# A change to a kernel

A Trainium2 kernel in raw Bass. Each change is traced through the code before it is run; then its result is given, and at the end why.

## The inputs

From the reference program:

~~~python
kernel_name = 'mk_prb_d1_jaxref_r8_7e4c6c'
~~~

The reference program's inputs, by name, type and shape:

~~~text
L0_attn_hidden_states: float32 [4, 1024, 128]
L0_attn_Wq: float32 [1024, 128]
L0_attn_Wk: float32 [1024, 128]
L0_attn_Wv: float32 [1024, 128]
L0_attn_Wa: float32 [16, 128]
L0_attn_ba: float32 [16]
L0_attn_Wb: float32 [16, 128]
L0_attn_bb: float32 [16]
L0_attn_conv_q_w: float32 [1024, 1, 4]
L0_attn_conv_q_b: float32 [1024]
L0_attn_conv_k_w: float32 [1024, 1, 4]
L0_attn_conv_k_b: float32 [1024]
L0_attn_conv_v_w: float32 [1024, 1, 4]
L0_attn_conv_v_b: float32 [1024]
L0_attn_Wg: float32 [1024, 128]
L0_attn_bg: float32 [1024]
L0_attn_Wo: float32 [128, 1024]
L0_ffn_gate_w: float32 [128, 8]
L0_ffn_gate_b: float32 [8]
L0_ffn_w1: float32 [8, 128, 512]
L0_ffn_b1: float32 [8, 512]
L0_ffn_w2: float32 [8, 512, 128]
L0_ffn_b2: float32 [8, 128]
~~~

## The kernel

This version passes the check below. Parts that the changes do not touch are left out, as marked.

~~~python
from contextlib import ExitStack
import concourse.bass as bass
from concourse import mybir
F32 = mybir.dt.float32
ALU = mybir.AluOpType
ACT = mybir.ActivationFunctionType
AX = mybir.AxisListType
B, T, D = 4, 1024, 128
H, DH = 16, 64
C = H * DH
TAPS = 4
E, FF = 8, 512
P = 128
S = B * T
NT = S // P
GT = 512 // P
NG = NT // GT
HP = C // P
KF = FF // P
CAPACITY = int(1.25 * S / E)
LN_EPS = 1e-5
NORM_EPS = 1e-12
CLIP = 5.0
# ... lines 24 to 29 stand in the diff
    def on(self, ins):
        ins.then_inc(self.sem, self.step)
        self.n += self.step
# ... lines 33 to 44 stand in the diff
        gate_w = sb("gate_w", [P, E])
        gate_b = sb("gate_b", [1, E])
        ones = sb("ones", [P, P])
# ... lines 48 to 54 left out
        prob = sb("prob", [P, NT, E])
# ... lines 56 to 58 left out
        chosen = sb("chosen", [P, NT, E])
        count = sb("count", [P, NT, E])
        total = sb("total", [P, NT, E])
        before = sb("before", [P, NT, E])
        x_in, small_in, ab_out = sem("x_in"), sem("small_in"), sem("ab_out")
        consts, var_ready, std_ready = sem("consts"), sem("var_ready"), sem("std_ready")
        xn_ready, xT_ps, xT_ready = sem("xn_ready"), sem("xT_ps"), sem("xT_ready")
        logit_ps, logit_max, prob_ready = sem("logit_ps"), sem("logit_max"), sem("prob_ready")
# ... lines 67 to 72 stand in the diff
        block = c2.enter_context(nc.Block())
        x_tiles = x.rearrange("b (n p) d -> p (b n) d", p=P)
        @block.sync
        def _(sp):
            for g in range(NG):
                sp.dma_start(res[:, g * GT:(g + 1) * GT, :], x_tiles[:, g * GT:(g + 1) * GT, :]).then_inc(x_in, 16)
                sp.wait_ge(x_in, 16 * (g + 1))
            sp.dma_start(gate_w[:], dram["gate_w"]).then_inc(small_in, 16)
            sp.dma_start(gate_b[:], dram["gate_b"].rearrange("(a e) -> a e", a=1)).then_inc(small_in, 16)
            sp.dma_start(w_ab[:, 0:H], dram["WaT"]).then_inc(small_in, 16)
            sp.dma_start(w_ab[:, H:2 * H], dram["WbT"]).then_inc(small_in, 16)
            sp.dma_start(b_ab[0:H, :], dram["ba"].rearrange("(h a) -> h a", a=1)).then_inc(small_in, 16)
# ... lines 85 to 90 stand in the diff
        @block.gpsimd
        def _(pool):
            chain = Tally(pool_chain)
            chain.on(nc.gpsimd.memset(ident[:], 0.0))
            chain.on(nc.gpsimd.memset(upto[:], 1.0))
            nc.gpsimd.memset(ones[:], 1.0).then_inc(consts, 1)
            chain.wait(pool)
            nc.gpsimd.affine_select(out=ident[:], in_=ident[:], compare_op=ALU.not_equal, fill=1.0, base=0,
                                    pattern=[[-1, P]], channel_multiplier=1).then_inc(consts, 1)
# ... lines 100 to 105 stand in the diff
            for n in range(NT):
                if n % GT == 0:
                    dve.wait_ge(x_in, 16 * (n // GT + 1))
                chain.on(nc.vector.bn_stats(stats[:, n, :], res[:, n, :]))
# ... lines 110 to 113 left out
            nc.vector.tensor_scalar(rstd[:], meanvar[:, :, 1], LN_EPS, None, ALU.add).then_inc(var_ready, 1)
# ... lines 115 to 117 left out
            for n in range(NT):
                nc.vector.tensor_scalar(xn[:, n, :], res[:, n, :], meanvar[:, n, 0:1], rstd[:, n:n + 1],
                                        ALU.subtract, ALU.mult).then_inc(xn_ready, 1)
            dve.wait_ge(gate_ps, 1)
            for i in range(2):
                half = slice(i * NT // 2, (i + 1) * NT // 2)
# ... lines 124 to 126 left out
                nc.vector.tensor_tensor(decay_x[:, half, :], raw, softplus[:, half, :], ALU.subtract).then_inc(clamped, 1)
# ... lines 128 to 154 left out
            nc.vector.tensor_scalar(chosen[:], place[:].rearrange("p e n -> p n e"), 1.5, None,
                                    ALU.is_lt).then_inc(chosen_ready, 1)
# ... lines 157 to 166 left out
            chain.on(nc.vector.tensor_copy(total[:], ps[7][:, NT * E:2 * NT * E].rearrange("p (n e) -> p n e", e=E)))
            chain.on(nc.vector.memset(before[:, 0, :], 0.0))
            chain.wait(dve)
            for n in range(1, NT):
                chain.on(nc.vector.tensor_tensor(before[:, n, :], before[:, n - 1, :], total[:, n - 1, :], ALU.add))
# ... lines 172 to 180 stand in the diff
            act.wait_ge(var_ready, 1)
            nc.scalar.activation(rstd[:], rstd[:], ACT.Sqrt).then_inc(std_ready, 1)
            for g in range(NG):
                act.wait_ge(xT_ps, g + 1)
                nc.scalar.activation(xT[:, g * 512:(g + 1) * 512], ps[g % 4][:], ACT.Copy).then_inc(xT_ready, 1)
            act.wait_ge(clamped, 2)
            for i in range(2):
                half = slice(i * NT // 2, (i + 1) * NT // 2)
# ... lines 189 to 193 left out
            nc.scalar.activation(softplus[:], softplus[:], ACT.Ln, bias=1.0).then_inc(softplus_ready, 1)
# ... lines 195 to 197 left out
            nc.scalar.activation(prob[:], prob[:], ACT.Exp).then_inc(prob_ready, 1)
            for g in range(NG):
                act.wait_ge(ab_ps, g + 1)
                nc.scalar.activation(ab[:, g * 512:(g + 1) * 512], ps[4 + g % 2][0:2 * H, :], ACT.Sigmoid,
                                     bias=b_ab[:]).then_inc(ab_ready, 1)
        @block.tensor
        def _(pe):
# ... lines 205 to 213 left out
            for n in range(NT):
                if n % GT == 0:
                    pe.wait_ge(xT_ready, n // GT + 1)
# ... lines 217 to 220 left out
            pe.wait_ge(xT_ready, NG)
# ... lines 222 to 229 left out
            for g in range(NG):
                if g >= 2:
                    pe.wait_ge(ab_ready, g - 1)
                nc.tensor.matmul(ps[4 + g % 2][0:2 * H, :], w_ab[:], xT[:, g * 512:(g + 1) * 512],
                                 start=True, stop=True).then_inc(ab_ps, 1)
            pe.wait_ge(chosen_ready, 1)
# ... lines 236 to 289 stand in the diff
    with ExitStack() as c2:
        def sb(name, shape):
            return c2.enter_context(nc.sbuf_tensor(name, shape, F32))
        sem = lambda name: ctx.enter_context(nc.semaphore(name))
        w = sb("w_qkv", [P, 3, P])
        taps = sb("taps", [P, HP, 3, TAPS])
        bias = sb("conv_bias", [P, HP, 3])
# ... lines 297 to 301 left out
        w_in, taps_in = [sem(f"w_in{a}") for a in range(3)], sem("taps_in")
        proj_ps, pre_ready, conv_ready = sem("proj_ps"), sem("pre_ready"), sem("conv_ready")
        conv_chain, qkv_ready = sem("conv_chain"), sem("qkv_ready")
        stored = [sem(f"stored{i}") for i in range(NBUF)]
        taps_now, bias_ready, first_tap, pads, apart = sem("taps_now"), sem("bias_ready"), sem("first_tap"), sem("pads"), sem("apart")
        block = c2.enter_context(nc.Block())
        names = ("q", "k", "v")
        @block.sync
        def _(sp):
            with nc.allow_non_contiguous_dma("taps and biases are small"):
                for a, name in enumerate(names):
                    sp.dma_start(taps[:, :, a, :], dram["conv_%s_w" % name].rearrange("(h p) o k -> p h (o k)", p=P)).then_inc(taps_in, 16)
                    sp.dma_start(bias[:, :, a], dram["conv_%s_b" % name].rearrange("(h p) -> p h", p=P)).then_inc(taps_in, 16)
            with nc.sync.Fori(0, HP) as hp:
                for i in range(STEPS):
                    a, b = divmod(i, B)
                    sp.wait_ge(qkv_ready, hp * STEPS + i + 1 + 2)
                    sp.dma_start(dram["qkv"][a, bass.ts(hp, P), b * T:(b + 1) * T], act_out[:, i % NBUF, :]).then_inc(stored[i % NBUF], 16)
            for i in range(NBUF):
                sp.wait_ge(stored[i], HP * (STEPS // NBUF) * 16 + 16)
        @block.gpsimd
        def _(pool):
            pool.sem_inc(proj_ps, 2 * STEPS)
            with nc.gpsimd.Fori(0, HP) as hp:
                for a, name in enumerate(names):
                    pool.wait_ge(proj_ps, hp * (2 * STEPS) + 2 * B * (a + 1))
                    pool.sem_inc(apart, 1)
                    pool.dma_start(w[:, a, :], dram["W%sT" % name][:, bass.ts(hp, P)]).then_inc(w_in[a], 16)
        @block.tensor
        def _(pe):
            pe.sem_inc(pre_ready, 4)
            with nc.tensor.Fori(0, HP) as hp:
                for i in range(STEPS):
                    a, b = divmod(i, B)
                    if b == 0:
                        pe.wait_ge(w_in[a], hp * 16 + 16)
                    pe.wait_ge(pre_ready, hp * (2 * STEPS) + 2 * i + 2)
                    for half in range(2):
                        ins = nc.tensor.matmul(ps[4 * (i % 2) + half][:], w[:, a, :],
                                               xT[:, b * T + half * 512:b * T + (half + 1) * 512], start=True, stop=True)
                        ins.then_inc(proj_ps, 1)
        @block.scalar
        def _(act):
# ... lines 345 to 348 left out
            with nc.scalar.Fori(0, HP) as hp:
                for i in range(STEPS + 1):
# ... lines 351 to 361 left out
                    if i:
# ... lines 363 to 365 left out
                        act.wait_ge(stored[o % NBUF], (hp * (STEPS // NBUF) + o // NBUF) * 16 + 16)
                        nc.scalar.activation(act_out[:, o % NBUF, :], conv[:, o % 2, :], ACT.Silu,
                                             bias=bias_now[:, o // B:o // B + 1]).then_inc(qkv_ready, 1)
        @block.vector
        def _(dve):
# ... lines 371 to 373 left out
            with nc.vector.Fori(0, HP) as hp:
                dve.wait_ge(conv_ready, hp * STEPS + 2)
                nc.vector.tensor_copy(tap_now[:], taps[:, bass.ds(hp, 1), :, :].rearrange("p o a k -> p (o a) k")).then_inc(taps_now, 1)
                for i in range(STEPS):
                    a = i // B
                    dve.wait_ge(first_tap, hp * STEPS + i + 1)
                    for j in range(1, TAPS):
                        if i == 0 and j == TAPS - 1:
                            dve.wait_ge(qkv_ready, hp * STEPS + 2)
                            nc.vector.tensor_copy(bias_now[:], bias[:, bass.ds(hp, 1), :].rearrange("p o a -> p (o a)")).then_inc(bias_ready, 1)
                        if j > 1:
                            dve.wait_ge(conv_chain, hp * (STEPS * (TAPS - 2)) + i * (TAPS - 2) + j - 1)
                        nc.vector.scalar_tensor_tensor(out=conv[:, i % 2, :], in0=pre[:, i % 2, j:j + T],
# ... lines 387 to 393 stand in the diff
    W = 32
# ... lines 395 to 402 stand in the diff
               diag_out=2 * 16 * R, diag_in=16, inv_chain=2 * (W - 1) + 1, inv_ready=1, inv_out=32, ring_in0=16 * R * CH // 2,
# ... lines 404 to 411 stand in the diff
        sems = {name: ctx.enter_context(nc.semaphore("c_" + name)) for name in PER}
        sem = lambda name: ctx.enter_context(nc.semaphore(name))
# ... lines 414 to 430 left out
        prod = sb("x_prod", [P, W, W])
        ring = sb("ring", [P, 2, 2, M4, P])
# ... lines 433 to 443 stand in the diff
        st_g = sb("st_g", [P, 2, P])
        r = sb("r", [P, M4, DH])
# ... lines 446 to 449 left out
        ones = sb("ones2", [P, P])
        free = prod[:].rearrange("p a b -> p (a b)")
        scr = xb[:, 1, :, :].rearrange("p s t -> p (s t)")[:, 0:512]
        setup, setup2, setup3, fin, fin_ps = sem("c_setup"), sem("c_setup2"), sem("c_setup3"), sem("c_fin"), sem("c_fin_ps")
        apart = sem("c_apart")
        push_ps, push_rows_ready, push_out, span_in, span_chain = [
            sem(n) for n in ("c_push_ps", "c_push_rows", "c_push_out", "c_span_in", "c_span_chain")]
        log_decay, beta, neg_cumlog = gates
        block = c2.enter_context(nc.Block())
# ... lines 459 to 469 left out
        class At:
            def __init__(self, eng, n):
                self.eng, self.n = eng, n
            def wait(self, name, count):
                self.eng.wait_ge(sems[name], self.n * PER[name] + (PER[name] + count))
                if self.eng is nc.sync:
                    self.apart()
            def apart(self):
                self.eng.sem_inc(apart, 1)
            def inc(self, ins, name, by=1):
                ins.then_inc(sems[name], by)
# ... lines 481 to 483 left out
        def _(sp):
            for name in PER:
                sp.sem_inc(sems[name], PER[name])
            with units(nc.sync) as hp:
                with nc.sync.Fori(0, 2) as bp:
                    e = At(sp, hp * 2 + bp)
                    rows, cols = bass.ts(hp, P), bass.ts(bp, 2 * T)
                    e.wait("qk_ps", 0)
# ... lines 492 to 500 stand in the diff
                        for i in range(R):
                            d = slice(i * W, (i + 1) * W)
# ... lines 503 to 518 left out
            sp.wait_ge(sems["y_out"], (UNITS + 1) * 32)
            sp.wait_ge(push_rows_ready, NG)
# ... lines 521 to 523 left out
            for half in range(2):
                past = BACK if half else 0
                for b in range(B):
                    rows = slice((half * B + b) * H, (half * B + b + 1) * H)
# ... lines 528 to 531 left out
        def _(pe):
            pe.wait_ge(setup, 7)
            pe.wait_ge(setup3, 2)
            mm = nc.tensor.matmul
            def front(e):
# ... lines 537 to 547 left out
                for c in range(CH + 1):
                    if c < CH:
                        e.wait("gam_ready", c - 2)
# ... lines 551 to 554 left out
                    if c >= 1:
                        e.wait("g_ready", c)
                        e.inc(mm(cum_ps[(c - 1) % 3], ident_bf[:], mask_bf[:], start=False, stop=True, skip_group_check=True), "mask_ps")
                        o = c - 1
                        e.wait("m_ready", o - 1)
# ... lines 560 to 590 stand in the diff
                e.wait("m32_ready", c + 1)
                e.wait("ring_in%d" % (c % 2), 16 * R * (c // 2 + 1))
                e.wait("w32_ready", c)
                for m in range(M4):
                    last = mm(ps[0][:, m * P:(m + 1) * P], m32[:, c % 2, m, :], ring[:, c % 2, 1, m, :], start=True, stop=True)
# ... lines 596 to 637 left out
            def chain_s(e, c):
                e.wait("uc_ready", c + 1)
                e.wait("y_ready", c)
# ... lines 641 to 644 left out
            def chain_y(e, c):
                e.wait("s_ready", c + 1)
                e.wait("p_ready", c + 1)
                for b in range(2):
                    mm(ps[6][:, b * P:(b + 1) * P], st[:, c % 2, b, :], qg[:, c, b, :], start=True, stop=False, skip_group_check=True)
                    for h in range(2):
                        m = 2 * b + h
                        last = mm(ps[6][heads[h], b * P:(b + 1) * P], u[:, m, :], pT[:, c % 2, m, :], start=False, stop=True,
                                  skip_group_check=True)
                e.inc(last, "y_ps")
            with units(nc.tensor) as hp:
# ... lines 656 to 662 stand in the diff
                    ahead_d(e, 0)
                    for c in range(CH):
                        chain_z0(e, c)
# ... lines 666 to 676 left out
            for n in range(NT):
                if n == 0:
                    pe.wait_ge(sems["push_ready"], UNITS + 1)
                    pe.wait_ge(sems["s_ready"], (UNITS + 1) * CH)
                    pe.wait_ge(sems["y_ready"], (UNITS + 1) * CH)
# ... lines 682 to 687 left out
        def _(act):
            fn = nc.scalar.activation
            act.wait_ge(setup, 7)
            with units(nc.scalar) as hp:
                with nc.scalar.Fori(0, 2) as bp:
# ... lines 693 to 705 left out
                    for c in range(CH + 1):
# ... lines 707 to 717 left out
                        e.wait("mask_ps", c)
                        for m in range(M4):
# ... lines 720 to 736 stand in the diff
                        for i in (0, 64):
                            last = fn(m32[i:i + 32, c % 2, :, i + 32:i + 64], neg_m[i:i + 32, of(c), i + 32:i + 64], ACT.Copy)
# ... lines 739 to 776 left out
        def _(pool):
# ... lines 778 to 813 left out
        def _(dve):
# ... lines 815 to 819 left out
            with units(nc.vector) as hp:
                with nc.vector.Fori(0, 2) as bp:
# ... lines 822 to 824 left out
                    def link(ins):
                        n[0] += 1
                        e.inc(ins, "vec_chain")
                        e.wait("vec_chain", n[0])
                    e.wait("m_ready", 0)
                    e.wait("gam_ready", 0)
                    for dst, src in ((la, log_decay), (bt, beta), (ng, neg_cumlog)):
# ... lines 832 to 842 stand in the diff
                        e.wait("kv_tok", c + 1)
                        e.inc(d.tensor_reduce(kmax[:, of(c)], tok[:, c, 0, :, :].rearrange("p b (h j) -> p (b h) j", h=2), AX.X, ALU.max,
# ... lines 845 to 854 left out
                    for c in range(CH):
                        e.wait("kk_ps", c + 1)
                        e.wait("gam_ready", c + 1)
# ... lines 858 to 868 left out
                    for s in range(W - 2, -1, -1):
                        w = W - 1 - s
                        e.inc(d.tensor_tensor(prod[:, 0:w, 0:w], xb[:, 1, s + 1:W, s + 1:W],
                                              diag[:, s:s + 1, s + 1:W].broadcast_to([P, w, w]), ALU.mult), "inv_chain")
                        i += 1
                        e.wait("inv_chain", i)
                        e.inc(d.tensor_reduce(xb[:, 1, s + 1:W, s], prod[:, 0:w, 0:w], AX.X, ALU.add), "inv_chain")
# ... lines 876 to 889 stand in the diff
                        e.inc(d.tensor_tensor(by_bh(pT[:, c % 2, :, :]), qk_pair, by_bh(gam[:, of(c), :]), ALU.mult), "p_ready")
                    def inverse(c):
                        e.wait("x32_ps", c + 1)
                        e.wait("z_ps", c - 1)
# ... lines 894 to 900 left out
                    e.wait("inv_chain", i + 1)
# ... lines 902 to 904 left out
                    for c in range(CH):
                        e.wait("z0_ps", c + 1)
                        e.wait("z_ps", c)
# ... lines 908 to 937 left out
                    e.inc(d.tensor_tensor(view, by_cbh(umax), by_cbh(kmax), ALU.mult), "push_ready")
# ... lines 939 to 949 left out
            push_now, keep = span[:, 0, :], span[:, 1, :]
            keep_next = xb[:, 0, :, :].rearrange("p s t -> p (s t)")[:, 0:W2]
            back = 1
            while back < BACK:
# ... lines 954 to 959 left out
                keep, keep_next = keep_next, keep
# ... lines 961 to 973 left out
def replay(nc, ctx, dram, tag=""):
    HALF = DH // 2
    TB = 32
    NB = T // TB
    G = B * H
    with ExitStack() as c2:
        def sb(name, shape):
            return c2.enter_context(nc.sbuf_tensor(name + tag, shape, F32))
        sem = lambda name: ctx.enter_context(nc.semaphore(name + tag))
# ... lines 983 to 996 left out
        y_out = [sem(f"y_out{i}") for i in range(2)]
        y_ready, chain_s, state_ready, qprod_ready = sem("y_ready"), sem("step_chain"), sem("state_ready"), sem("qprod_ready")
        LOADS = 2 * B * 3
        block = c2.enter_context(nc.Block())
        rows = lambda half, b: slice(half * G + b * H, half * G + (b + 1) * H)
        @block.sync
        def _(sp):
# ... lines 1004 to 1020 left out
        def _(pe):
            pe.nop()
        @block.gpsimd
        def _(pool):
            with nc.gpsimd.Fori(0, NB // 2) as it:
                for t in range(2 * TB):
                    par, tt = divmod(t, TB)
                    pool.wait_ge(state_ready, it * (2 * TB) + t + 1)
                    nc.gpsimd.tensor_tensor(qprod[:, t % 2, :, :], state[:],
                                            qk[:, par, 0, :, tt:tt + 1].rearrange("p j o -> p o j").broadcast_to([P, HALF, DH]),
                                            ALU.mult).then_inc(qprod_ready, 1)
        @block.scalar
        def _(act):
            with nc.scalar.Fori(0, NB // 2) as it:
                for par in range(2):
                    act.wait_ge(norm_sq, it * 2 + par + 1)
                    nc.scalar.activation(norm[:], norm[:], ACT.Sqrt).then_inc(norm_root, 1)
                    act.wait_ge(y_ready, it * 2 + par + 1 + 2)
                    for half in range(2):
                        for b in range(B):
                            tok = bass.ds(it * (2 * TB) + (b * T + par * TB), TB)
                            act.dma_start(dram["yT"][:, tok].rearrange("(h g i) t -> g h i t", h=H, g=2)[half],
                                          y[rows(half, b), par, :, :]).then_inc(y_out[par], 16)
            for par in range(2):
                act.wait_ge(y_out[par], NB // 2 * 2 * B * 16 + 16)
# ... lines 1046 to 1099 left out
def gate_and_output(nc, ctx, ps, xT, res, dram, out):
    with ExitStack() as c2:
        def sb(name, shape):
            return c2.enter_context(nc.sbuf_tensor(name, shape, F32))
        sem = lambda name: ctx.enter_context(nc.semaphore(name))
# ... lines 1105 to 1109 left out
        w_in, g_ps, g_ready = sem("wgo_in"), sem("g_ps"), sem("g_ready")
        y_in = [sem(f"y_in{i}") for i in range(2)]
        gated, o_ps, o_ready, o_out = sem("gated"), sem("o_ps"), sem("o_ready"), sem("o_out")
        block = c2.enter_context(nc.Block())
        out_tiles = out.rearrange("b (n p) d -> p (b n) d", p=P)
        @block.sync
        def _(sp):
            sp.dma_start(wg[:], dram["WgT"]).then_inc(w_in, 16)
            sp.dma_start(wo[:], dram["WoT"].rearrange("(h p) d -> p h d", p=P)).then_inc(w_in, 16)
            with nc.allow_non_contiguous_dma("bg is small"):
                sp.dma_start(bg[:], dram["bg"].rearrange("(h p) -> p h", p=P)).then_inc(w_in, 16)
            for g in range(NG):
                if g >= 2:
                    sp.wait_ge(gated, (g - 1) * HP)
                sp.dma_start(yt[:, g % 2, :, :], dram["yT"][:, g * 512:(g + 1) * 512].rearrange("(h p) t -> p h t", p=P)).then_inc(y_in[g % 2], 16)
        @block.gpsimd
        def _(pool):
            for g in range(NG):
                pool.wait_ge(o_ready, g + 1)
                pool.dma_start(out_tiles[:, g * GT:(g + 1) * GT, :], res[:, g * GT:(g + 1) * GT, :]).then_inc(o_out, 16)
            pool.wait_ge(o_out, 16 * NG)
        @block.tensor
        def _(pe):
            pe.wait_ge(w_in, 48)
            for g in range(NG + 1):
                if g < NG:
                    for hp in range(HP):
                        u = g * HP + hp
                        if u >= 4:
                            pe.wait_ge(g_ready, u - 3)
                        nc.tensor.matmul(ps[u % 4][:], wg[:, hp * P:(hp + 1) * P], xT[:, g * 512:(g + 1) * 512],
                                         start=True, stop=True).then_inc(g_ps, 1)
                if g >= 1:
                    o = g - 1
                    pe.wait_ge(gated, (o + 1) * HP)
                    if o >= 2:
                        pe.wait_ge(o_ready, o - 1)
                    for j in range(GT):
                        for hp in range(HP):
                            last = nc.tensor.matmul(ps[4 + o % 2][:, j * P:(j + 1) * P], gate[:, o % 2, hp, j * P:(j + 1) * P],
                                                    wo[:, hp, :], start=(hp == 0), stop=(hp == HP - 1))
                    last.then_inc(o_ps, 1)
        @block.scalar
        def _(act):
            act.wait_ge(w_in, 48)
            for g in range(NG):
                if g >= 2:
                    act.wait_ge(o_ps, g - 1)
                for hp in range(HP):
                    u = g * HP + hp
                    act.wait_ge(g_ps, u + 1)
                    nc.scalar.activation(gate[:, g % 2, hp, :], ps[u % 4][:], ACT.Silu, bias=bg[:, hp:hp + 1]).then_inc(g_ready, 1)
        @block.vector
        def _(dve):
            for g in range(NG):
                dve.wait_ge(y_in[g % 2], (g // 2 + 1) * 16)
                for hp in range(HP):
                    dve.wait_ge(g_ready, g * HP + hp + 1)
                    nc.vector.tensor_tensor(gate[:, g % 2, hp, :], gate[:, g % 2, hp, :], yt[:, g % 2, hp, :],
                                            ALU.mult).then_inc(gated, 1)
                dve.wait_ge(o_ps, g + 1)
                rows = res[:, g * GT:(g + 1) * GT, :]
                nc.vector.tensor_tensor(rows, rows, ps[4 + g % 2][:].rearrange("p (j d) -> p j d", d=D),
                                        ALU.add).then_inc(o_ready, 1)
def build(nc, x, dram, out):
    dram["push"] = nc.dram_tensor("push_scratch", (H, S), F32, kind="Internal").ap()
    with ExitStack() as ctx:
        PS = ctx.enter_context(nc.psum_tensor("PS", [P, 8, 512], F32))
# ... lines 1178 to 1192 stand in the diff
                replay(nc, ctx, dram)
        gate_and_output(nc, ctx, ps, xT, res, dram, out)
# ... lines 1195 to 1207 left out
    arrays, dram = {}, {}
# ... lines 1209 to 1211 left out
        dram[name] = nc.dram_tensor("in_" + name, a.shape, mybir.dt.from_np(a.dtype), kind="ExternalInput").ap()
# ... lines 1213 to 1221 left out
~~~

## The check

Each version is built for the chip and then run in the instruction-level simulator with its race detector on. The run must end, and the outputs must be finite and agree with the reference within bounds. A version can fail by a data race, a semaphore race, a deadlock, NaN or inf, wrong values, a read of memory that it has not written, or a refusal by the build. The simulator fills memory that was never written with NaN and refuses most reads of bytes that still belong to an earlier tile.

## Change 1, to the kernel above

~~~diff
--- before.py
+++ after.py
@@ -24,6 +24,8 @@
 SAFE = 4.9
 BACK = 32
 FALLBACK = True
+ROWS = E * CAPACITY
+FAR = 1 << 20
 class Tally:
     def __init__(self, sem, base=0, step=1):
         self.sem, self.base, self.step, self.n = sem, base, step, 0
@@ -33,12 +35,17 @@
         return self.n
     def wait(self, eng, n=None):
         eng.wait_ge(self.sem, self.base + (self.n if n is None else n))
-def norm_and_route(nc, ctx, ps, x, xT, res, wte, ident, gates, dram):
+def norm_and_route(nc, ctx, ps, x, xT, res, route, ident, gates, dram):
     def sb(name, shape):
         return c2.enter_context(nc.sbuf_tensor(name, shape, F32))
     with ExitStack() as c2:
         sem = lambda name: ctx.enter_context(nc.semaphore(name))
-        xn = sb("xn", [P, NT, D])
+        xn = route["xn"]
+        wte = sb("wte", [P, NT, E])
+        eoff = sb("eoff", [P, E])
+        zero = sb("zero", [P, CAPACITY])
+        slot = sb("slot", [P, 2, NT])
+        away = sb("away", [P, 2, NT])
         stats = sb("stats", [P, NT, 6])
         meanvar = sb("meanvar", [P, NT, 2])
         rstd = sb("rstd", [P, NT])
@@ -67,6 +74,7 @@
         ab_ps, ab_ready = sem("ab_ps"), sem("ab_ready")
         chosen_ready, count_ps, dve_chain = sem("chosen_ready"), sem("count_ps"), sem("dve_chain")
         pool_chain = sem("pool_chain")
+        zeroed, buf_clear = sem("zeroed"), sem("buf_clear")
         gate_ps, clamped, exp_ready, softplus_ready, logs_ready, cumlog_ps = [
             sem(n) for n in ("gate_ps", "clamped", "exp_ready", "softplus_ready", "logs_ready", "cumlog_ps")]
         log_decay, beta, neg_cumlog = gates
@@ -85,6 +93,11 @@
             sp.dma_start(b_ab[H:2 * H, :], dram["bb"].rearrange("(h a) -> h a", a=1)).then_inc(small_in, 16)
             sp.dma_start(b_ab_row[:, 0:H], dram["ba"].rearrange("(a h) -> a h", a=1)).then_inc(small_in, 16)
             sp.dma_start(b_ab_row[:, H:2 * H], dram["bb"].rearrange("(a h) -> a h", a=1)).then_inc(small_in, 16)
+            sp.wait_ge(zeroed, 1)
+            for e in range(E):
+                sp.dma_start(dram["moe_in"][e * CAPACITY:(e + 1) * CAPACITY, :].rearrange("(p r) d -> p (r d)", p=P),
+                             zero[:]).then_inc(buf_clear, 16)
+            sp.wait_ge(buf_clear, 16 * E)
             sp.wait_ge(ab_ready, NG)
             sp.dma_start(dram["ab"], ab[:]).then_inc(ab_out, 16)
             sp.wait_ge(ab_out, 16)
@@ -100,6 +113,9 @@
             nc.gpsimd.affine_select(out=upto[:], in_=upto[:], compare_op=ALU.is_ge, fill=0.0, base=0,
                                     pattern=[[1, P]], channel_multiplier=-1).then_inc(consts, 1)
             nc.gpsimd.memset(beats[:], 0.0).then_inc(consts, 1)
+            nc.gpsimd.memset(zero[:], 0.0).then_inc(zeroed, 1)
+            for e in range(E):
+                nc.gpsimd.memset(eoff[:, e:e + 1], float(e * CAPACITY)).then_inc(zeroed, 1)
         @block.vector
         def _(dve):
             chain = Tally(dve_chain)
@@ -172,9 +188,35 @@
                 chain.wait(dve)
             chain.on(nc.vector.tensor_tensor(count[:], count[:], before[:], ALU.add))
             chain.wait(dve)
-            chain.on(nc.vector.tensor_scalar(count[:], count[:], float(CAPACITY) + 0.5, None, ALU.is_lt))
-            chain.wait(dve)
-            chain.on(nc.vector.tensor_tensor(wte[:], prob[:], count[:], ALU.mult))
+            keep, spot, mine = total, before, chosen
+            by_e = lambda t: t.unsqueeze(2).broadcast_to([P, NT, E])
+            chain.on(nc.vector.tensor_scalar(keep[:], count[:], float(CAPACITY) + 0.5, None, ALU.is_lt))
+            chain.wait(dve)
+            dve.wait_ge(zeroed, 1 + E)
+            chain.on(nc.vector.tensor_tensor(keep[:], keep[:], chosen[:], ALU.mult))
+            chain.on(nc.vector.tensor_tensor(count[:], count[:], eoff[:].unsqueeze(1).broadcast_to([P, NT, E]), ALU.add))
+            chain.wait(dve)
+            chain.on(nc.vector.tensor_tensor(wte[:], prob[:], keep[:], ALU.mult))
+            chain.on(nc.vector.tensor_tensor(spot[:], count[:], keep[:], ALU.mult))
+            chain.wait(dve)
+            chain.on(nc.vector.tensor_reduce(slot[:, 0, :], spot[:], AX.X, ALU.max))
+            chain.on(nc.vector.tensor_reduce(slot[:, 1, :], spot[:], AX.X, ALU.add))
+            chain.wait(dve)
+            chain.on(nc.vector.tensor_tensor(slot[:, 1, :], slot[:, 1, :], slot[:, 0, :], ALU.subtract))
+            for i, same in enumerate((ALU.is_equal, ALU.is_lt)):
+                chain.on(nc.vector.tensor_tensor(mine[:], spot[:], by_e(slot[:, 0, :]), same))
+                chain.wait(dve)
+                chain.on(nc.vector.tensor_tensor(mine[:], mine[:], wte[:], ALU.mult))
+                chain.wait(dve)
+                chain.on(nc.vector.tensor_reduce(route["share"][:, i, :], mine[:], AX.X, ALU.add))
+                chain.wait(dve)
+            chain.on(nc.vector.tensor_scalar(away[:], slot[:], 0.5, float(FAR), ALU.is_lt, ALU.mult))
+            chain.on(nc.vector.tensor_scalar(slot[:], slot[:], -1.0, None, ALU.add))
+            chain.wait(dve)
+            chain.on(nc.vector.tensor_tensor(away[:], away[:], slot[:], ALU.add))
+            chain.on(nc.vector.tensor_scalar(route["fetch"][:], slot[:], 0.0, None, ALU.max))
+            chain.wait(dve)
+            chain.on(nc.vector.tensor_copy(route["put"][:], away[:]))
             chain.wait(dve)
         @block.scalar
         def _(act):
@@ -236,54 +278,138 @@
             flat = chosen[:].rearrange("p n e -> p (n e)")
             nc.tensor.matmul(ps[7][:, 0:NT * E], upto[:], flat, start=True, stop=True)
             nc.tensor.matmul(ps[7][:, NT * E:2 * NT * E], ones[:], flat, start=True, stop=True).then_inc(count_ps, 1)
-def expert_biases(nc, ctx, ps, res, wte, b1, ident, dram):
+def experts(nc, ctx, PS, ps, res, route, ident, dram):
+    CT = CAPACITY // P
+    HALF = CAPACITY // 2
     with ExitStack() as c2:
         def sb(name, shape):
             return c2.enter_context(nc.sbuf_tensor(name, shape, F32))
         sem = lambda name: ctx.enter_context(nc.semaphore(name))
-        b1_rows = sb("b1_rows", [E * KF, P])
-        b2 = sb("b2", [E, D])
-        wteT = sb("wteT", [E, S])
-        b_in, setup_ps, setup_ready = sem("b_in"), sem("setup_ps"), sem("setup_ready")
-        bias_ps, bias_added = sem("bias_ps"), sem("bias_added")
+        xn = route["xn"]
+        w1, w2 = sb("w1", [P, E, FF]), sb("w2", [P, E, KF, D])
+        b1_rows, b1 = sb("b1_rows", [E * KF, P]), sb("b1", [P, E * KF])
+        b2 = sb("b2", [1, E * D])
+        ones = sb("one_row", [1, P])
+        rows_in = sb("rows_in", [P, 2, CT, D])
+        xeT = sb("xeT", [P, 2, CAPACITY])
+        hidden = sb("hidden", [P, 2, KF, CAPACITY])
+        rows_out = sb("rows_out", [P, 2, CT, D])
+        back = sb("back", [P, 2, NT, D])
+        w_in, put_done, one_ready = sem("moe_w_in"), sem("put_done"), sem("one_ready")
+        xe_in = [sem("xe_in%d" % i) for i in range(2)]
+        b1_ps, b1_ready = sem("b1_ps"), sem("b1_ready")
+        xe_ps, xe_ready, h_ps, h_ready, o_ps, o_ready = [
+            sem(n) for n in ("xe_ps", "xe_ready", "h_ps", "h_ready", "oe_ps", "oe_ready")]
+        stored = [sem("oe_stored%d" % i) for i in range(2)]
+        fetched, first_added = [sem("fetched%d" % i) for i in range(NG)], sem("first_added")
         block = c2.enter_context(nc.Block())
+        rows_of = lambda t, e: t[e * CAPACITY:(e + 1) * CAPACITY, :].rearrange("(j p) d -> p j d", p=P)
         @block.sync
         def _(sp):
-            sp.dma_start(b1_rows[:], dram["b1"].rearrange("e (k f) -> (e k) f", f=P)).then_inc(b_in, 16)
-            sp.dma_start(b2[:], dram["b2"]).then_inc(b_in, 16)
+            sp.dma_start(b1_rows[:], dram["b1"].rearrange("e (k f) -> (e k) f", f=P)).then_inc(w_in, 16)
+            sp.dma_start(b2[:], dram["b2"].rearrange("(a e) d -> a (e d)", a=1)).then_inc(w_in, 16)
+            sp.dma_start(w1[:], dram["w1"].rearrange("e d f -> d e f")).then_inc(w_in, 16)
+            sp.dma_start(w2[:], dram["w2"].rearrange("e (k f) d -> f e k d", f=P)).then_inc(w_in, 16)
+            sp.wait_ge(put_done, 2 * NT * 16)
+            for e in range(E):
+                if e >= 2:
+                    sp.wait_ge(xe_ps, e - 1)
+                sp.dma_start(rows_in[:, e % 2, :, :], rows_of(dram["moe_in"], e)).then_inc(xe_in[e % 2], 16)
+                if e >= 1:
+                    sp.wait_ge(o_ready, e)
+                    sp.dma_start(rows_of(dram["moe_out"], e - 1), rows_out[:, (e - 1) % 2, :, :]).then_inc(stored[(e - 1) % 2], 16)
+            sp.wait_ge(o_ready, E)
+            sp.dma_start(rows_of(dram["moe_out"], E - 1), rows_out[:, (E - 1) % 2, :, :]).then_inc(stored[(E - 1) % 2], 16)
+        @block.gpsimd
+        def _(pool):
+            nc.gpsimd.memset(ones[:], 1.0).then_inc(one_ready, 1)
+            for n in range(NT):
+                for i in range(2):
+                    pool.indirect_dma_start(dram["moe_in"], bass.IndirectOffsetOnAxis(ap=route["put"][:, i, n:n + 1], axis=0),
+                                            xn[:, n, :], None, bounds_check=ROWS - 1, oob_is_err=False).then_inc(put_done, 16)
+            for i in range(2):
+                pool.wait_ge(stored[i], 16 * E // 2)
+            for n in range(NT):
+                for i in range(2):
+                    pool.indirect_dma_start(back[:, i, n, :], None, dram["moe_out"],
+                                            bass.IndirectOffsetOnAxis(ap=route["fetch"][:, i, n:n + 1], axis=0)).then_inc(fetched[n // GT], 16)
         @block.tensor
         def _(pe):
-            pe.wait_ge(b_in, 32)
-            nc.tensor.transpose(ps[0][:, 0:E * KF], b1_rows[:], ident[0:E * KF, 0:E * KF]).then_inc(setup_ps, 1)
-            for g in range(NG):
-                if g >= 2:
-                    pe.wait_ge(setup_ready, g)
-                for j in range(GT):
-                    last = nc.tensor.transpose(ps[1 + g % 2][0:E, j * P:(j + 1) * P], wte[:, g * GT + j, :], ident[:])
-                last.then_inc(setup_ps, 1)
-            for g in range(NG):
-                pe.wait_ge(setup_ready, g + 2)
-                if g >= 2:
-                    pe.wait_ge(bias_added, g - 1)
-                for j in range(GT):
-                    n = g * GT + j
-                    last = nc.tensor.matmul(ps[6 + g % 2][:, j * P:(j + 1) * P], wteT[:, n * P:(n + 1) * P], b2[:],
-                                            start=True, stop=True)
-                last.then_inc(bias_ps, 1)
+            mm = nc.tensor.matmul
+            def turn(e):
+                pe.wait_ge(xe_in[e % 2], 16 * (e // 2 + 1))
+                if e >= 1:
+                    pe.wait_ge(xe_ready, e)
+                for j in range(CT):
+                    last = nc.tensor.transpose(ps[j // 3][:, j % 3 * P:(j % 3 + 1) * P], rows_in[:, e % 2, j, :], ident[:])
+                last.then_inc(xe_ps, 1)
+            pe.wait_ge(w_in, 64)
+            nc.tensor.transpose(ps[6][:, 0:E * KF], b1_rows[:], ident[0:E * KF, 0:E * KF]).then_inc(b1_ps, 1)
+            pe.wait_ge(one_ready, 1)
+            turn(0)
+            for e in range(E):
+                pe.wait_ge(xe_ready, e + 1)
+                for k in range(KF):
+                    u = e * KF + k
+                    if u >= 2:
+                        pe.wait_ge(h_ready, u - 1)
+                    for half in range(2):
+                        last = mm(ps[2 + 2 * (k % 2) + half][:, 0:HALF], w1[:, e, k * P:(k + 1) * P],
+                                  xeT[:, e % 2, half * HALF:(half + 1) * HALF], start=True, stop=True)
+                    last.then_inc(h_ps, 1)
+                if e + 1 < E:
+                    turn(e + 1)
+                pe.wait_ge(h_ready, (e + 1) * KF)
+                if e == 0:
+                    pe.wait_ge(b1_ready, 1)
+                else:
+                    pe.wait_ge(o_ready, e)
+                for j in range(CT):
+                    out = ps[6 + j // 3][:, j % 3 * P:(j % 3 + 1) * P]
+                    for k in range(KF):
+                        mm(out, hidden[:, e % 2, k, j * P:(j + 1) * P], w2[:, e, k, :], start=(k == 0), stop=False)
+                    last = mm(out, ones[:], b2[:, e * D:(e + 1) * D], start=False, stop=True)
+                last.then_inc(o_ps, 1)
         @block.scalar
         def _(act):
-            act.wait_ge(setup_ps, 1)
-            nc.scalar.activation(b1[:], ps[0][:, 0:E * KF], ACT.Copy).then_inc(setup_ready, 1)
-            for g in range(NG):
-                act.wait_ge(setup_ps, g + 2)
-                nc.scalar.activation(wteT[:, g * 512:(g + 1) * 512], ps[1 + g % 2][0:E, :], ACT.Copy).then_inc(setup_ready, 1)
+            act.wait_ge(b1_ps, 1)
+            nc.scalar.activation(b1[:], ps[6][:, 0:E * KF], ACT.Copy).then_inc(b1_ready, 1)
+            act.wait_ge(b1_ready, 1)
+            def take(e):
+                act.wait_ge(xe_ps, e + 1)
+                if e >= 2:
+                    act.wait_ge(h_ps, (e - 1) * KF)
+                nc.scalar.activation(xeT[:, e % 2, 0:3 * P], ps[0][:, 0:3 * P], ACT.Copy)
+                nc.scalar.activation(xeT[:, e % 2, 3 * P:CAPACITY], ps[1][:, 0:CAPACITY - 3 * P], ACT.Copy).then_inc(xe_ready, 1)
+            take(0)
+            for e in range(E):
+                for k in range(KF):
+                    u = e * KF + k
+                    act.wait_ge(h_ps, u + 1)
+                    if k == 0 and e >= 2:
+                        act.wait_ge(o_ps, e - 1)
+                    nc.scalar.activation(hidden[:, e % 2, k, :].rearrange("p (a t) -> p a t", a=2),
+                                         PS[:, 2 + 2 * (k % 2):4 + 2 * (k % 2), 0:HALF], ACT.Relu, bias=b1[:, u:u + 1]).then_inc(h_ready, 1)
+                if e + 1 < E:
+                    take(e + 1)
         @block.vector
         def _(dve):
-            for g in range(NG):
-                dve.wait_ge(bias_ps, g + 1)
-                rows = res[:, g * GT:(g + 1) * GT, :]
-                nc.vector.tensor_tensor(rows, rows, ps[6 + g % 2][:].rearrange("p (j d) -> p j d", d=D),
-                                        ALU.add).then_inc(bias_added, 1)
+            for e in range(E):
+                dve.wait_ge(o_ps, e + 1)
+                if e >= 2:
+                    dve.wait_ge(stored[e % 2], 16 * (e // 2))
+                flat = rows_out[:, e % 2, :, :].rearrange("p j d -> p (j d)")
+                nc.vector.tensor_copy(flat[:, 0:3 * P], ps[6][:, 0:3 * P])
+                nc.vector.tensor_copy(flat[:, 3 * P:CAPACITY], ps[7][:, 0:CAPACITY - 3 * P]).then_inc(o_ready, 1)
+            for n in range(NT):
+                dve.wait_ge(fetched[n // GT], 32 * GT)
+                for i in range(2):
+                    if i == 1:
+                        dve.wait_ge(first_added, n + 1)
+                    ins = nc.vector.scalar_tensor_tensor(out=res[:, n, :], in0=back[:, i, n, :], scalar=route["share"][:, i, n:n + 1],
+                                                         in1=res[:, n, :], op0=ALU.mult, op1=ALU.add)
+                    if i == 0:
+                        ins.then_inc(first_added, 1)
 def project(nc, ctx, ps, xT, dram):
     STEPS = 3 * B
     NBUF = 3
@@ -387,7 +513,7 @@
                                                        scalar=tap_now[:, a, j:j + 1], in1=conv[:, i % 2, :],
                                                        op0=ALU.mult, op1=ALU.add)\
                             .then_inc(conv_ready if j == TAPS - 1 else conv_chain, 1)
-def chunked(nc, ctx, PS, ps, xT, res, wte, b1, ident, gates, unsafe, dram):
+def chunked(nc, ctx, PS, ps, ident, gates, unsafe, dram):
     CH = T // P
     M4 = 4
     CM = CH * M4
@@ -395,8 +521,6 @@
     R = P // W
     BF16 = mybir.dt.bfloat16
     UNITS = HP * B // 2
-    assert HP == E
-    GU = NG // 2
     LOG_LIMIT = 1500.0
     PER = dict(qkv_in=48, kv_ps=CH, kv_tok=CH, k_sq=CH, ss_ready=CH, km_ready=CH, root_ready=1, vec_chain=6, vec_ready=1, mv_ready=CH,
                cum_ps=CH, g_ready=CH, mask_ps=CH, gam_ready=CH, kk_ps=CH, m_ready=CH, kgqg_ready=CH,
@@ -404,8 +528,7 @@
                ring_in1=16 * R * CH // 2, m32_ready=CH, qk_ps=CH, p_ready=CH, w32_ps=CH,
                w32_ready=CH, x32_ps=CH, x2_ready=CH, t32_ps=CH, t2_ready=CH, w64_ps=CH, w64_ready=CH, x64_ps=CH, x64_ready=CH,
                z0_ps=CH, r_ready=CH, z_ps=CH, u_ready=CH, uc_ready=CH, um_ready=CH, s_ps=CH, sg_ready=CH, s_ready=CH,
-               y_ps=CH, y_ready=CH, y_out=16 * 2, push_ready=1,
-               w_in=32, moe_vecs=1, h_ps=GU * KF, h_ready=GU * KF, out_ps=GU, out_added=GU)
+               y_ps=CH, y_ready=CH, y_out=16 * 2, push_ready=1)
     with ExitStack() as c2:
         def sb(name, shape, dt=F32):
             return c2.enter_context(nc.sbuf_tensor(name, shape, dt))
@@ -433,11 +556,8 @@
         m32 = sb("m32", [P, 2, M4, P])
         w32 = sb("w32", [P, M4, P])
         late = sb("late", [P, 8, M4 * P])
-        hidden = late[:].rearrange("p (a k) t -> p a k t", a=2)
         push_rows = late[0:H].rearrange("h a t -> h (a t)")
         pT, x2 = [late[:, 2 * i:2 * i + 2, :].rearrange("p a (m t) -> p a m t", m=M4) for i in range(2)]
-        w1, w2 = sb("w1", [P, FF]), sb("w2", [P, KF, D])
-        b1_now, wte_now = sb("b1_now", [P, KF]), sb("wte_now", [P, GU * GT])
         t2 = sb("t2", [64, M4, 64])
         w64 = sb("w64", [P, M4, 64])
         st = sb("st", [P, 2, 2, P])
@@ -492,9 +612,6 @@
                     e.wait("kgqg_ready", 0)
                     for i, t in enumerate((q, k, v)):
                         e.inc(sp.dma_start(t[:].rearrange("p b t -> p (b t)"), dram["qkv"][i, rows, cols]), "qkv_in", 16)
-                    e.wait("out_ps", 0)
-                    e.inc(sp.dma_start(w1[:], dram["w1"][bass.ds(hp, 1), :, :].rearrange("o d f -> d (o f)")), "w_in", 16)
-                    e.inc(sp.dma_start(w2[:], dram["w2"][bass.ds(hp, 1), :, :].rearrange("o (k f) d -> f (o k) d", f=P)), "w_in", 16)
                     for c0, c1 in ((0, CH - 2), (CH - 2, CH)):
                         e.wait("m_ready", c1)
                         ms = slice(c0 * M4, c1 * M4)
@@ -560,31 +677,11 @@
                         for b, h, m in each:
                             last = mm(kk_ps[o % 2][h][:, b * P:(b + 1) * P], kc[heads[h], o, b, :], kc[heads[h], o, b, :], start=True, stop=True)
                         e.inc(last, "kk_ps")
-            def moe(e, bp):
-                e.wait("m_ready", CH)
-                e.wait("gam_ready", CH)
-                e.wait("w_in", 32)
-                e.wait("inv_chain", 36)
-                for g in range(GU + 1):
-                    if g < GU:
-                        for k in range(KF):
-                            u = g * KF + k
-                            if u >= 4:
-                                e.wait("h_ready", u - 3)
-                            e.inc(mm(ps[u % 4], w1[:, k * P:(k + 1) * P], xT[:, bass.ds(bp * (GU * 512) + g * 512, 512)],
-                                     start=True, stop=True), "h_ps")
-                    if g >= 1:
-                        o = g - 1
-                        e.wait("h_ready", (o + 1) * KF)
-                        for j in range(GT):
-                            for k in range(KF):
-                                last = mm(ps[4 + o][:, j * P:(j + 1) * P], hidden[:, o % 2, k, j * P:(j + 1) * P], w2[:, k, :],
-                                          start=(k == 0), stop=(k == KF - 1))
-                        e.inc(last, "out_ps")
             def ahead_a(e, c):
                 e.wait("p_ready", c)
                 if c == 0:
-                    e.wait("out_added", GU)
+                    e.wait("m_ready", CH)
+                    e.wait("gam_ready", CH)
                 for b, h, m in each:
                     last = mm(ps[3 + h][:, b * P:(b + 1) * P], kc[heads[h], c, b, :], qc[heads[h], c, b, :], start=True, stop=True)
                 e.inc(last, "qk_ps")
@@ -656,7 +753,6 @@
                 with nc.tensor.Fori(0, 2) as bp:
                     e = At(pe, hp * 2 + bp)
                     front(e)
-                    moe(e, bp)
                     ahead_a(e, 0)
                     ahead_b(e, 0)
                     ahead_c(e, 0)
@@ -720,17 +816,6 @@
                             cm = (c - 1) * M4 + m
                             last = fn(gam[:, cm, :], cum_ps[(c - 1) % 3][:, m * P:(m + 1) * P], ACT.Exp, bias=ng[:, cm:cm + 1])
                         e.inc(last, "gam_ready")
-                    e.wait("moe_vecs", 1)
-                    for u in range(GU * KF):
-                        g, k = divmod(u, KF)
-                        if g >= 2:
-                            e.wait("out_ps", g - 1)
-                        e.wait("h_ps", u + 1)
-                        if u == 0:
-                            e.wait("z_ps", 0)
-                            e.wait("y_ps", 0)
-                        e.inc(fn(hidden[:, g % 2, k, :], ps[u % 4], ACT.Relu, bias=b1_now[:, k:k + 1]), "h_ready")
-                    e.wait("out_ps", GU)
                     def blocks32(c):
                         e.wait("m_ready", c + 1)
                         e.wait("w32_ps", c - 1)
@@ -832,11 +917,6 @@
                         view = src[:].rearrange("p (b c) h -> p c b h", b=B)[:, :, bass.ds(bp * 2, 2), bass.ds(hp * 2, 2)]
                         last = d.tensor_copy(dst[:].rearrange("p (c b h) -> p c b h", c=CH, b=2), view)
                     link(last)
-                    e.wait("h_ready", 0)
-                    e.wait("out_added", 0)
-                    d.tensor_copy(b1_now[:], b1[:, bass.ds(hp * KF, KF)])
-                    e.inc(d.tensor_copy(wte_now[:], wte[:, bass.ds(bp * (GU * GT), GU * GT), bass.ds(hp, 1)].rearrange("p n o -> p (n o)")),
-                          "moe_vecs")
                     for c in range(CH):
                         e.wait("k_sq", c + 1)
                         e.inc(d.tensor_reduce(ss[:, of(c)], sq[:, c % 2, :, :].rearrange("p b (h j) -> p (b h) j", h=2), AX.X, ALU.add), "ss_ready")
@@ -876,14 +956,6 @@
                         i += 1
                         e.wait("inv_chain", i)
                     e.inc(d.tensor_copy(xb[:, 0, :, :], xb[:, 1, :, :].rearrange("p t s -> p s t")), "inv_ready")
-                    for g in range(GU):
-                        e.wait("out_ps", g + 1)
-                        for j in range(GT):
-                            n = g * GT + j
-                            row = res[:, bass.ds(bp * (GU * GT) + n, 1), :].rearrange("p o d -> p (o d)")
-                            last = d.scalar_tensor_tensor(out=row, in0=ps[4 + g][:, j * P:(j + 1) * P], scalar=wte_now[:, n:n + 1],
-                                                          in1=row, op0=ALU.mult, op1=ALU.add)
-                        e.inc(last, "out_added")
                     def decays(c):
                         e.wait("qk_ps", c + 1)
                         e.wait("y_ps", c - 1)
@@ -1178,15 +1250,21 @@
         ps = [PS[:, i, :] for i in range(8)]
         xT = ctx.enter_context(nc.sbuf_tensor("xT", [P, S], F32))
         res = ctx.enter_context(nc.sbuf_tensor("res", [P, NT, D], F32))
-        wte = ctx.enter_context(nc.sbuf_tensor("wte", [P, NT, E], F32))
         ident = ctx.enter_context(nc.sbuf_tensor("ident", [P, P], F32))
         gates = [ctx.enter_context(nc.sbuf_tensor(name, [P, NT, H], F32)) for name in ("log_decay", "beta", "neg_cumlog")]
         unsafe = ctx.enter_context(nc.sbuf_tensor("unsafe", [P, 1], mybir.dt.int32))
-        norm_and_route(nc, ctx, ps, x, xT, res, wte, ident, gates, dram)
-        b1 = ctx.enter_context(nc.sbuf_tensor("b1", [P, E * KF], F32))
-        expert_biases(nc, ctx, ps, res, wte, b1, ident, dram)
+        dram["moe_in"] = nc.dram_tensor("moe_in", (ROWS, D), F32, kind="Internal").ap()
+        dram["moe_out"] = nc.dram_tensor("moe_out", (ROWS, D), F32, kind="Internal").ap()
+        with ExitStack() as c2:
+            I32 = mybir.dt.int32
+            route = {"xn": c2.enter_context(nc.sbuf_tensor("xn", [P, NT, D], F32)),
+                     "share": c2.enter_context(nc.sbuf_tensor("share", [P, 2, NT], F32)),
+                     "put": c2.enter_context(nc.sbuf_tensor("put", [P, 2, NT], I32)),
+                     "fetch": c2.enter_context(nc.sbuf_tensor("fetch", [P, 2, NT], I32))}
+            norm_and_route(nc, ctx, ps, x, xT, res, route, ident, gates, dram)
+            experts(nc, ctx, PS, ps, res, route, ident, dram)
         project(nc, ctx, ps, xT, dram)
-        chunked(nc, ctx, PS, ps, xT, res, wte, b1, ident, gates, unsafe, dram)
+        chunked(nc, ctx, PS, ps, ident, gates, unsafe, dram)
         if FALLBACK:
             flag = nc.values_load(unsafe[0:1, 0:1], min_val=0, max_val=1)
             with nc.If(flag != 0):
~~~

### Trace

1. The hunks, in order.
   - Constants `ROWS = E * CAPACITY` and `FAR = 1 << 20`.
   - `norm_and_route`: `xn` comes from `route`. New tiles are `wte`, `eoff`, `zero`, `slot`, `away`. New semaphores are `zeroed`, `buf_clear`.
   - SP gains eight DMAs from `zero` to `dram["moe_in"]`.
   - Pool gains 1 + E memsets.
   - VectorE gets slot arithmetic writing `share`, `fetch`, `put`.
   - `experts` replaces `expert_biases`: scatter, eight expert MLPs in all eight PSUM banks, gather, weighted add into `res`.
   - `chunked` loses `moe`, its tiles, seven semaphores and its waits; `ahead_a` now waits on `m_ready` and `gam_ready`.
   - `build` creates two DRAM scratches and `route`.

2. Sizes. CAPACITY = int(1.25·4096/8) = 640, ROWS = 5120, CT = 5, HALF = 320, NG = 8, GT = 4. The view `"(p r) d -> p (r d)"` of 640×128 rows gives [128, 640], matching `zero`. Bytes per partition in `experts`:
   - outer tiles about 39,428 and `route` 17,152;
   - `w1` and `w2` 32,768; the small tiles 5,248;
   - `rows_in`, `xeT`, `rows_out` 15,360; `hidden` 20,480; `back` 32,768.

   The total is 163,204, well below about 208 KiB.

3. Could SP read `zero` too early, since `zeroed` is also raised by the `eoff` memsets? The `zero` memset is the first to increment it. All nine increments come from Pool in order, each core working through its queue, so value 1 belongs to `zero`. VectorE waits for `1 + E` = 9 before `eoff`. All eight clears are awaited by `buf_clear >= 128`, the full sum. The scatters stand in a later Block, so clear and scatter are ordered.

4. Slot values. With the inclusive prefix count, `count` is 1..640 for a kept token, then `e*640 + pos`. `spot` is zero where not kept. `slot0` is the maximum and `slot1` the sum minus the maximum. Two kept: both positions. One kept: `slot1 = 0`. None kept: both zero. The sum is at most 10,240, exact in fp32. Index = slot − 1, in 0..5119. An absent slot gives −1 + 1048576 = 1048575, exact and above `bounds_check=ROWS - 1`, with `oob_is_err=False`. `fetch` becomes 0 there, a row that expert 0 stores.

5. Shares. For `is_equal` with `slot0 = 0`, every expert matches, but `wte = prob*keep` is zero. For `is_lt`, unkept entries match as well and are multiplied by zero. Only the second kept expert survives. Row 0 of `moe_out` is finite, so a zero share adds zero.

6. VectorE hazards. `keep` is `total` and `spot` is `before`; their last reads come no later than the waited `count` add. `mine` is `chosen`, read by PE before `count_ps` and by the `keep` product, which is waited. Each read of a fresh result has a `chain.wait` in between, including `slot[:, 0, :]` before `mine`. One pair has none: `away` reads `slot`, then `tensor_scalar(slot[:], slot[:], -1.0, ...)` overwrites it. Is this a race? It is a write after a read on one engine. The Trainium skill's VectorE page calls that queue strict FIFO with a drained pipe between ops, and its warning is about read-after-write. The later op likely writes behind the earlier one's reads, so stale data is unlikely. How the race detector treats it is not printed. This stays a small risk.

7. Scatter. 2·32 DMAs of 16 give `put_done` = 1024, and SP waits for `2 * NT * 16` = 1024 before any load. Could two scatters in flight hit one row? Each kept (token, expert) pair has its own position, and absent ones are skipped, so the rows are disjoint. A checker that charged each scatter with the whole `moe_in` would object; nothing printed settles that.

8. SP loop. e=0 loads. e=1 loads, waits `o_ready` 1, stores expert 0. e=2 waits `xe_ps` 1 and loads into slot 0, whose transposes are done. e=7 waits `xe_ps` 6, then `o_ready` 7. PE `turn(e+1)` needs load e+1, which SP issues after `o_ready` e, that is after outputs of expert e−1. PE produced those before starting expert e. No cycle. Load 2 on `xe_in[0]` follows consumption of load 0, so partial DMA counts cannot mix. `stored[0]` behaves alike: store 2 follows VectorE's wait for 16.

9. PE and ScalarE. `turn` writes ps[0] columns 0:384 and ps[1] columns 0:256, after `xe_ready >= e`. Hidden matmuls use banks 2/3 for even k and 4/5 for odd, 320 fp32 columns each. u=2 waits `h_ready` 1, so u=0 has been read; u=31 waits 30. Relu reads `PS[:, 2:4, 0:320]`, two banks in one instruction, which the Trainium skill's advanced-details page permits. `take(2)` waits `h_ps` 4, all expert 0 reads of `xeT[0]`. `hidden` at e=2 waits `o_ps` 1. ScalarE waits on its own `b1_ready` before using `b1` as a bias.

10. Output banks. j=0..2 use ps[6], j=3,4 ps[7]. Each column block completes its four products plus the bias row before the next starts. Does `start=(k == 0)` damage a neighbour? The Trainium skill's PSUM page says it clears bits, not data, over the bank; the neighbour is already complete. The `b1` transpose in ps[6] is read before `b1_ready` 1, waited at e=0. Later experts wait `o_ready` e. The one-row bias operands have K = 1 on both sides, with `ones` behind `one_ready`.

11. Gather. Pool waits both `stored` at 64, four stores each, so all 5120 rows are written. Each `fetched[g]` gets 8·16 = 128 = `32 * GT`, the full sum. `res` for i=1 waits `first_added` n+1. No DMA survives the Block: weights, puts, stores and fetches are all awaited. The four-dimensional `w2` source has e stride 65536 = 4·16384, so e and k collapse to one dimension and three remain.

12. `chunked`. `moe` had begun writing banks 0..5 after `m_ready` CH and `gam_ready` CH (also `w_in` and `inv_chain` 36); `ahead_a` keeps the first two and writes banks 3 and 4. Were removed waits protecting `late`? ScalarE had waited `z_ps` 0 and `y_ps` 0 because `hidden` covered all of it. Now `decays(0)` writes `pT` parity 0 after `y_ps` −1, which is 7 of the previous unit's 8, finishing c=6, the last user of that parity. `x2` has `z_ps` c−1 likewise. `ahead_a` still waits for `m32_ready`, `ring_in`, `w32_ready`. `blocks32` keeps `m_ready` and `w32_ps`. Some front lines with bank assignments and the readiness of `qc` are left out; no printed line breaks them.

13. Names. New semaphores are `oe_ps`, `oe_ready`, `oe_stored`, `moe_w_in`, distinct from the later `o_ps`, `o_ready`, `stored`. The net gain is 26 − 12 = 14, and the visible families stay under the 256 on the core, of which some are reserved.

14. Weighing. No certain fault appears. The riskiest new access is the pair of indirect scatters into `moe_in` followed by SP's loads; it is closed by `sp.wait_ge(put_done, 2 * NT * 16)` together with distinct positions. Residual doubts are the checker's view of concurrent scatters, the unwaited `slot` overwrite, and the removed ordering before `ahead_a`. The forecast is a pass.

Verdict before the run: it passes the check (chance of passing: 71 in 100).

### Result

The version passed the check. It also gave the right result on a Trainium2 chip.

## Why change 1 passed

A near version failed with a semaphore race:

~~~text
SemaphoreRace: DVE (I-1581) waits for semaphore $141 fetched0 >= 32, which can be met by Pool (I-875) (incremented it to 16), Pool (I-878) (incremented it to 32) and also by Pool (I-911) (incremented it to 112), Pool (I-914) (incremented it to 128): on hardware the wait may pass after either.
~~~

From that version to this one:

~~~diff
--- before.py
+++ after.py
@@ -302,5 +302,5 @@
             sem(n) for n in ("xe_ps", "xe_ready", "h_ps", "h_ready", "oe_ps", "oe_ready")]
         stored = [sem("oe_stored%d" % i) for i in range(2)]
-        fetched, first_added = [sem("fetched%d" % i) for i in range(2)], sem("first_added")
+        fetched, first_added = [sem("fetched%d" % i) for i in range(NG)], sem("first_added")
         block = c2.enter_context(nc.Block())
         rows_of = lambda t, e: t[e * CAPACITY:(e + 1) * CAPACITY, :].rearrange("(j p) d -> p j d", p=P)
@@ -333,5 +333,5 @@
                 for i in range(2):
                     pool.indirect_dma_start(back[:, i, n, :], None, dram["moe_out"],
-                                            bass.IndirectOffsetOnAxis(ap=route["fetch"][:, i, n:n + 1], axis=0)).then_inc(fetched[n % 2], 16)
+                                            bass.IndirectOffsetOnAxis(ap=route["fetch"][:, i, n:n + 1], axis=0)).then_inc(fetched[n // GT], 16)
         @block.tensor
         def _(pe):
@@ -403,5 +403,5 @@
                 nc.vector.tensor_copy(flat[:, 3 * P:CAPACITY], ps[7][:, 0:CAPACITY - 3 * P]).then_inc(o_ready, 1)
             for n in range(NT):
-                dve.wait_ge(fetched[n % 2], 32 * (n // 2 + 1))
+                dve.wait_ge(fetched[n // GT], 32 * GT)
                 for i in range(2):
                     if i == 1:
~~~

The easiest place to break is the gather at the end of `experts`. Pool issues 64 indirect DMAs without waiting between them, while VectorE consumes `back[:, i, n, :]` tile by tile. The Trainium skill's DMA page says DMAs in flight that share a semaphore can fill each other's count, so a wait on that semaphore proves that the counted data landed only if it asks for everything that can have been added, apart from increments ordered after the counted ones.

Here `.then_inc(fetched[n // GT], 16)` gives each semaphore four tiles times two fetches: 8 × 16 = 128. `dve.wait_ge(fetched[n // GT], 32 * GT)` asks for 128. No other increment of that semaphore exists, so it passes only when all eight fetches have completed.

The near version used `fetched[n % 2]` with `32 * (n // 2 + 1)`. Its even semaphore took 16 × 2 × 16 = 512 in total, and tile 0 waited for 32. The message says that 32 could be met by I-875 and I-878, and also by I-911 and I-914, which raise it to 112 and 128. By the issue order these are likely tile 6's fetches, so VectorE could have read a tile 0 that had not landed. The scatter side follows the same rule: `put_done` is awaited at its full 1024.

The trace in hindsight. The forecast was right. Step 11 decided it: `fetched[g]` gets 128, "the full sum". Step 1 is false in "seven semaphores": `w_in`, `moe_vecs`, `h_ps`, `h_ready`, `out_ps` and `out_added` are six. Step 13 is false in "26 − 12 = 14": five from `expert_biases` plus six make 11, so 15. Step 12 is false in "banks 0..5": GU = 4, so `ps[4 + o]` reaches bank 7 and `moe` wrote 0 to 7. For step 6, the strict FIFO queue stands in the Trainium skill's PSUM and TensorE pages, while its VectorE page gives the drain and the read-after-write warning. The pass settles, for the checker, the concurrent scatters of step 7 and the unwaited `slot` overwrite of step 6; the chip run also gave the right result. Step 12 rested partly on left-out front lines.

To carry over. Where several DMAs in flight increment one semaphore and a consumer waits on it, compare the awaited value with the sum of all increments that can have been issued by then and are not ordered after the counted ones; a smaller value does not show which DMA landed.
